# A change to a kernel

A Trainium2 kernel in raw Bass. Each change is traced through the code before it is run; then its result is given, and at the end why.

## The inputs

The reference program's inputs, by name, type and shape:

~~~text
x: float32 [12500, 256]
src: int32 [212500]
dst: int32 [212500]
edge_weight: float32 [212500]
L0_ffn_gamma: float32 [256]
L0_ffn_beta: float32 [256]
L0_ffn_Wr: float32 [256, 8]
L0_ffn_br: float32 [8]
L0_ffn_W1: float32 [8, 256, 512]
L0_ffn_b1: float32 [8, 512]
L0_ffn_W2: float32 [8, 512, 256]
L0_ffn_b2: float32 [8, 256]
~~~

## The kernel

This version passes the check below. Parts that the changes do not touch are left out, as marked.

~~~python
import numpy as np
import concourse.bass as bass
from concourse import mybir
from contextlib import ExitStack
F32 = mybir.dt.float32
F32R = mybir.dt.float32r
BF16 = mybir.dt.bfloat16
I32 = mybir.dt.int32
U32 = mybir.dt.uint32
ALU = mybir.AluOpType
ACT = mybir.ActivationFunctionType
AX = mybir.AxisListType
P = 128
N, D = 12500, 256
NEDGE = 212500
E, H = 8, 512
EPS = 1e-5
KD, KH = D // P, H // P
EROWS, ECOLS = 125, NEDGE // 125
EBLK = -(-ECOLS // P)
# ... lines 21 to 23 left out
ROW0 = 9
PICK = 8
ROUNDS = -(-EBLK * EROWS // PICK)
G = 7
TILES = -(-N // P)
GROUPS = TILES // G
PARTS = ((0, 4), (4, G))
PAIRS = [(s, min(s + 2, G)) for s in range(0, G, 2)]
NP = len(PAIRS)
LAST = N - (TILES - 1) * P
PAIR = 2 * P
NPAIR = (2 * N - E) // PAIR + E
CAP = (TILES + 2) * P
SPARE = 2
TABLE = NPAIR + 7
SLOTS = E * CAP + SPARE * P
META = 4
ROW = D + META
OUT_ROWS = N + PAIR
PIECES = E * KD
EARLY = 8
W2B = 2
BESIDE = GROUPS - 2
LATE = [(2, n) for n in range(BESIDE, PIECES)] + [(1, n) for n in range(EARLY, PIECES)]
LB = 5
ZB = 2
MB = 4
YB = 4
UN = 4
RZ = 3
TAIL = UN + NPAIR % UN
def wait_from(engine, sem, value):
    if not isinstance(value, int) or value > 0:
# ... lines 57 to 67 stand in the diff
PLACE_STEPS = 10
def experts(nc, engine, tile_expert, i):
    _, numbers = nc.values_load_multi_w_load_instructions(
        tile_expert[0:1, bass.ds(UN * i, 8)], engines=(engine.engine,), min_val=0, max_val=E - 1,
        skip_runtime_bounds_check_because="the table is cut off at the last expert")
    return numbers
class Steps:
    def __init__(self, engine, sem, start):
        self.engine, self.sem, self.start, self.n = engine, sem, start, 0
    def did(self, ins):
        ins.then_inc(self.sem, 1)
        self.n += 1
    def wait(self, apart=None):
        self.engine.wait_ge(self.sem, self.start + self.n)
        if apart is not None:
            self.engine.sem_inc(apart, 1)
    def then(self, ins):
        self.did(ins)
        self.wait()
def build(nc, x, src, dst, edge_weight, gamma, beta, Wr, br, W1, b1, W2, b2, out):
    ctx = ExitStack()
    with ctx:
        def sb(name, shape, dt):
            return ctx.enter_context(nc.sbuf_tensor(name, shape, dt))
        def sem(name):
            return ctx.enter_context(nc.semaphore(name))
        slots = nc.dram_tensor("slots", [SLOTS, ROW], F32, kind="Internal").ap()
# ... lines 95 to 100 left out
        onesb = sb("onesb", [P, P], BF16)
        before = sb("before", [P, P], BF16)
        iota_d = sb("iota_d", [P, D], F32)
# ... lines 104 to 128 left out
        wanted = sb("wanted", [P, PICK], U32)
# ... lines 130 to 135 left out
        n_max = sb("n_max", [1, 1], I32)
        bn6 = sb("bn6", [P, 2, G, 6], F32)
        mv = sb("mv", [P, 2, G, 2], F32)
        var_u = sb("var_u", [P, 2, G], F32)
# ... lines 140 to 163 stand in the diff
        tiles_f = sb("tiles_f", [P, E], F32)
        ends = sb("ends", [P, E], F32)
        jump = sb("jump", [P, E], F32)
# ... lines 167 to 174 stand in the diff
        wadd = sb("wadd", [P, 2], F32)
        b1T = sb("b1T", [P, E * KH], F32)
# ... lines 177 to 203 stand in the diff
        key_raw = raw[0]
# ... lines 205 to 217 stand in the diff
        zin = [sb(f"zin{i}", [P, 2, ROW], F32) for i in range(ZB)]
        xh = [sb(f"xh{i}", [P, KD * PAIR], F32R) for i in range(2)]
        xl = [sb(f"xl{i}", [P, KD * PAIR], F32R) for i in range(2)]
# ... lines 221 to 228 stand in the diff
        dve_passed = sem("dve_passed")
        pool_passed = sem("pool_passed")
        raw_in = [sem(f"raw_in{h}") for h in range(2)]
        small_in = sem("small_in")
# ... lines 233 to 253 left out
        stage2_in = [sem(f"stage2_in{i}") for i in range(W2B)]
        w2_high = sem("w2_high")
        w2_low = sem("w2_low")
        late_in = [sem(f"late_in{i}") for i in range(LB)]
# ... lines 258 to 266 left out
        x_in = [[sem(f"x_in{i}_{h}") for h in range(2)] for i in range(2)]
        x1_out = [sem(f"x1_out{h}") for h in range(2)]
# ... lines 269 to 282 left out
        place_step = sem("place_step")
        gap_ready = sem("gap_ready")
        egap_ready = sem("egap_ready")
        chosen_ready = sem("chosen_ready")
# ... lines 287 to 297 stand in the diff
        xh_ready = sem("xh_ready")
        xl_ready = sem("xl_ready")
        meta_step = sem("meta_step")
        yid_ready = sem("yid_ready")
        meta_ready = sem("meta_ready")
# ... lines 303 to 310 left out
        y_ready = sem("y_ready")
        y_out = [[sem(f"y_out{i}_{n}") for n in range(2)] for i in range(YB)]
        x_tiled = x[0:(TILES - 1) * P, :].rearrange("(n p) d -> p n d", p=P)
        out_tiled = out[0:(TILES - 1) * P, :].rearrange("(n p) d -> p n d", p=P)
        def load_edges(engine, a, i):
            rows = a.rearrange("(p c) -> p c", p=EROWS)
            for h, (left, right) in enumerate(EHALF):
                for lo, hi in EPARTS:
                    engine.dma_start(raw[i].bitcast(a.dtype)[lo:hi, left:right], rows[lo:hi, left:right]).then_inc(raw_in[h], 16)
        block = ctx.enter_context(nc.Block())
        @block.sync
        def _(sp):
# ... lines 323 to 328 left out
            def load_x(g, b, h, full=True):
                lo, hi = PARTS[h]
                if full or h == 0:
                    sp.dma_start(xg[b][:, lo:hi, :], x_tiled[:, bass.ds(g * G + lo, hi - lo), :]).then_inc(x_in[b][h], 16)
                else:
                    sp.dma_start(xg[b][:, lo:hi - 1, :], x_tiled[:, g * G + lo:g * G + hi - 1, :]).then_inc(x_in[b][h], 16)
                    sp.dma_start(xg[b][0:LAST, G - 1, :], x[(TILES - 1) * P:N, :]).then_inc(x_in[b][h], 16)
# ... lines 336 to 353 left out
            def load_late(m):
                b, (w, n) = m % LB, LATE[m]
                if m < W2B:
                    sp.wait_ge(w2_low, BESIDE - W2B + m + 1)
                elif m < LB:
                    sp.wait_ge(xT_mm, NP * GROUPS)
                else:
                    sp.wait_ge(late_low, m - LB + 1)
                    if LATE[m - LB][0] == 1:
                        sp.wait_ge(late_read, m - LB - (PIECES - BESIDE) + 1)
                if w == 2:
                    sp.dma_start(late[b].rearrange("p (k d) -> p k d", k=2), piece2(n)).then_inc(late_in[b], 16)
                else:
                    sp.dma_start(late[b], piece1(n)).then_inc(late_in[b], 16)
# ... lines 368 to 371 left out
            sp.wait_ge(block_turned, EBLK)
# ... lines 373 to 383 left out
            turn_over(GROUPS - 3, 1, full=False)
            load_w2(GROUPS - 4)
            turn_over(GROUPS - 2, 0, load=False)
            load_w2(GROUPS - 3)
            for m in range(LB):
                load_late(m)
            lo, hi = PARTS[1]
            sp.wait_ge(g_added, NP * GROUPS)
            sp.dma_start(out_tiled[:, (GROUPS - 1) * G:(GROUPS - 1) * G + lo, :], x1g[:, 0:lo, :]).then_inc(x1_out[0], 16)
            sp.dma_start(out_tiled[:, (GROUPS - 1) * G + lo:TILES - 1, :], x1g[:, lo:G - 1, :]).then_inc(x1_out[1], 16)
# ... lines 394 to 404 stand in the diff
                for h in range(2):
# ... lines 406 to 444 stand in the diff
            pool.wait_ge(s_const, 3)
            pool.affine_select(out=ident[:, :], in_=ident[:, :], compare_op=ALU.not_equal, fill=1.0,
                               base=0, pattern=[[-1, P]], channel_multiplier=1)
            pool.affine_select(out=before[:, :], in_=before[:, :], compare_op=ALU.is_gt, fill=0.0,
                               base=0, pattern=[[1, P]], channel_multiplier=-1)
            pool.memset(ones[:, :], 1.0)
            pool.iota(first_no[:, :], pattern=[[0, 1]], base=1 - ROW0 * ECOLS, channel_multiplier=1, allow_small_or_imprecise_dtypes=True)
# ... lines 452 to 461 left out
            pool.iota(tok[:, :], pattern=[[P, G]], base=0, channel_multiplier=1, allow_small_or_imprecise_dtypes=True).then_inc(s_const, 1)
            def low1(n):
                e, k = n // KD, n % KD
                wait_apart(pool, w1_high, n + 1, pool_passed)
                pool.tensor_tensor(w1l[:, e, k, :], stage[n], w1h[:, e, k, :].bitcast(F32), ALU.subtract).then_inc(w1_low, 1)
            def fetch(r):
                wait_apart(pool, wanted_ready, r + 1, pool_passed)
                for j in range(PICK):
                    pool.indirect_dma_start(pw[:, j:j + 1], None, edge_weight.rearrange("(n a) -> n a", a=1),
                                            bass.IndirectOffsetOnAxis(ap=wanted[:, j:j + 1], axis=0)).then_inc(weights_in, 16)
            fetch(0)
            pool.wait_ge(n_max_ready, 1)
            most = pool.value_load(n_max[0:1, 0:1], min_val=0, max_val=ECT)
            with pool.If(most > PICK):
                with pool.Fori(1, ROUNDS) as r:
# ... lines 477 to 482 stand in the diff
                wait_apart(pool, routed, g + 1, pool_passed)
                for s in range(G):
# ... lines 485 to 493 stand in the diff
                for c in range(YB):
                    if c != u and (c < u or not isinstance(i, int) or i > 0):
                        for n in range(2):
                            wait_apart(pool, y_out[c][n], 16 * (i if c < u else i - 1) + apart, pool_passed)
                wait_apart(pool, yid_ready, j + 1, pool_passed)
                for n in range(2):
                    wait_apart(pool, y_ready, 2 * j + n + 1, pool_passed)
                    pool.indirect_dma_start(out[:, :], bass.IndirectOffsetOnAxis(ap=yid[u % MB][:, n:n + 1], axis=0),
                                            ysb[u % YB][:, n, :], None, compute_op=ALU.add).then_inc(y_out[u % YB][n], 16)
            for h in range(2):
                pool.wait_ge(x1_out[h], 16 * (GROUPS + h))
            pool.wait_ge(filled, 16 * (E + 2))
# ... lines 506 to 509 left out
            with pool.Fori(2, NPAIR // UN) as i:
                for u in range(UN):
                    scatter_add(i, u)
            for u in range(NPAIR % UN):
                scatter_add(NPAIR // UN, u)
# ... lines 515 to 520 stand in the diff
                return bank[b][:, 0:n]
            pe.wait_ge(s_const, 4)
            for i in range(EBLK):
                if i % 7 == 0:
                    pe.wait_ge(keys_ready, i // 7 + 1)
                m = P if i < EBLK - 1 else ELAST
                nc.tensor.transpose(bank[i // 4][0:m, (i % 4) * P:(i % 4) * P + EROWS],
                                    key_raw[:, i * P:i * P + m], ident[0:EROWS, 0:EROWS]).then_inc(block_turned, 1)
            pe.wait_ge(block_out, 4)
            pe.wait_ge(wrg_ready, 1)
            for k in range(KD):
                last = nc.tensor.matmul(bank[6][:, 0:E], betb[:, k, :], wr[:, k, :], start=(k == 0), stop=(k == KD - 1))
            last.then_inc(lbias_mm, 1)
            def bias_columns(out_, w_, n):
                e, k = n // KD, n % KD
                for hb in range(KH):
                    at = E * KH * k + KH * e + hb
                    last = nc.tensor.matmul(out_[:, at:at + 1], w_[:, hb * P:(hb + 1) * P], bet[:, k:k + 1], start=True, stop=True)
                return last
            def bias(lo, hi):
                for n in range(lo, hi):
                    pe.wait_ge(stage_in[n], 16)
                    bias_columns(bank[7][:, 64:], stage[n], n).then_inc(w1_read, 1)
            def late_bias(lo, hi):
                for m in range(lo, hi):
                    if LATE[m][0] == 1:
                        pe.wait_ge(late_in[m % LB], 16 * (m // LB) + 16)
                        bias_columns(bank[6][:, 64:], late[m % LB], LATE[m][1]).then_inc(late_read, 1)
            bias(0, BIAS_FIRST)
            def pick_rows(r):
# ... lines 551 to 553 left out
                for q in range(2):
                    last = nc.tensor.matmul(bank[q], ones[:, :], diag_key[:, 4 * q:4 * q + 4, :].rearrange("p j n -> p (j n)"), start=True, stop=True)
                last.then_inc(rows_ready, 1)
            def product(turn_no, column):
                for j in range(PICK):
                    pe.wait_ge(hot_ready, PICK * turn_no + j + 1)
                    for m in range(KD):
                        last = nc.tensor.matmul(bank[4 + m][:, column:column + D], hot_s[j % 2][:, m * P:(m + 1) * P], hot_d[j % 2],
# ... lines 562 to 577 left out
            def turn(pair, source, target):
                for a, s in enumerate(range(*pair)):
                    for k in range(KD):
                        last = nc.tensor.transpose(target[:, a * D + k * P:a * D + (k + 1) * P], source[:, s, k * P:(k + 1) * P], ident[:, :])
                return last
            def turn_x(g, q):
# ... lines 584 to 586 left out
                turn(PAIRS[q], xn, bank[q % 2]).then_inc(xT_mm, 1)
            def edge_product(g, q):
                pe.wait_ge(xT_ready, NP * g + q + 1)
                wait_from(pe, g_added, used(g, q))
                for a in range(PAIRS[q][1] - PAIRS[q][0]):
                    for k in range(KD):
                        last = nc.tensor.matmul(bank[2 + q % 2][:, a * D:(a + 1) * D], xT[q % 2][:, a * D + k * P:a * D + (k + 1) * P], table[:, k, :],
                                                start=(k == 0), stop=(k == KD - 1))
                last.then_inc(g_ready, 1)
            def turn_z(g, q, b):
                pe.wait_ge(z_ready, G * g + PAIRS[q][1])
                turn(PAIRS[q], zg[b], bank[4 + q % 2]).then_inc(zT_mm, 1)
            def logits(g, q):
                pe.wait_ge(zT_ready, NP * g + q + 1)
                for a, s in enumerate(range(*PAIRS[q])):
                    for k in range(KD):
                        last = nc.tensor.matmul(bank[6][:, s * E:(s + 1) * E], zT[q % 2][:, a * D + k * P:a * D + (k + 1) * P], wrg[:, k, :],
                                                start=(k == 0), stop=(k == KD - 1))
                last.then_inc(logits_ready, 1)
# ... lines 606 to 611 left out
            def group(g, b, x_side=True, z_side=True, older=True):
# ... lines 613 to 617 left out
                    turn_x(g, 3)
                if older:
                    ranks(g - 2)
# ... lines 621 to 634 stand in the diff
            group(0, 0, z_side=False, older=False)
            group(1, 1, older=False)
            for g in range(2, GROUPS):
                group(g, g % 2)
            group(GROUPS, 0, x_side=False)
# ... lines 640 to 646 stand in the diff
            pe.wait_ge(w2_low, BESIDE)
            pe.wait_ge(late_low, len(LATE))
            def turn_pair(i, u):
                j, b = UN * i + u, u % 2
                pe.wait_ge(z_in[u % ZB], 16 * (UN // ZB) * i + 16 * (u // ZB) + 16)
                wait_from(pe, xl_ready, j - 1)
                for k in range(KD):
                    for n in range(2):
                        last = nc.tensor.transpose(bank[b][:, k * PAIR + n * P:k * PAIR + (n + 1) * P], zin[u % ZB][:, n, k * P:(k + 1) * P], ident[:, :])
                last.then_inc(zx_mm, 1)
            def up(i, u):
# ... lines 658 to 660 left out
                for q in range(2):
                    wait_from(pe, h_ready, 2 * (j - 2) + q + 1 if isinstance(i, int) else 2 * j + q - 3)
                    for m in range(2):
                        hb = 2 * q + m
                        for k in range(KD):
                            for w, xs in ((0, xh), (1, xh), (0, xl)):
                                last = nc.tensor.matmul(bank[2 + 2 * b + q][:, m * PAIR:(m + 1) * PAIR], w1s[b][:, w, k, hb * P:(hb + 1) * P],
                                                        xs[b][:, k * PAIR:(k + 1) * PAIR], start=(k == 0 and w == 0 and xs is xh),
                                                        stop=(k == KD - 1 and xs is xl))
                    last.then_inc(h_mm, 1)
# ... lines 671 to 709 left out
        def _(dve):
# ... lines 711 to 725 left out
            for k in range(KD):
                v.tensor_scalar(wrg[:, k, :], wr[:, k, :], gam[:, k:k + 1], None, ALU.mult)
                last = v.tensor_scalar(betb[:, k, :], ones[:, :], bet[:, k:k + 1], None, ALU.mult)
# ... lines 729 to 795 left out
            def pick_round(r, start, spare=None, second=None):
                first = spare is not None
# ... lines 798 to 885 left out
            def route(g, b, full=True):
                t = Steps(dve, route_step, ROUTE_STEPS * g)
                dve.wait_ge(logits_ready, NP * g + NP)
                t.did(v.tensor_tensor(lg[:, :, :], bank[6][:, 0:G * E].rearrange("p (s e) -> p s e", s=G), over_tiles(lbias[:, :]), ALU.add))
                yield
                for k, l in ((0, lg), (1, lg2)):
                    t.wait()
                    t.did(v.tensor_reduce(best[:, k, :], l[:, :, :], AX.X, ALU.max))
                    yield
                    t.wait()
                    t.did(v.tensor_tensor(tmp8[:, :, :], l[:, :, :], over_experts(best[:, k, :]), ALU.is_equal))
                    yield
                    t.wait()
                    t.did(v.tensor_tensor(tmp8[:, :, :], tmp8[:, :, :], over_tiles(first_e[:, :]), ALU.mult))
                    yield
                    t.wait()
                    t.did(v.tensor_reduce(which[:, k, :], tmp8[:, :, :], AX.X, ALU.max))
                    yield
                    t.wait()
                    t.did(v.tensor_tensor(oh[:, k, :, :], over_tiles(first_e[:, :]), over_experts(which[:, k, :]), ALU.is_equal))
                    yield
                    if k == 0:
                        t.wait()
                        t.did(v.scalar_tensor_tensor(out=lg2[:, :, :], in0=oh[:, 0, :, :], scalar=-3.0e38, in1=lg[:, :, :], op0=ALU.mult, op1=ALU.add))
                        yield
                v.tensor_tensor(gap[:, :], best[:, 1, :], best[:, 0, :], ALU.subtract).then_inc(gap_ready, 1)
                t.wait()
                by_tile = chosen[:, :, 1:G + 1].rearrange("p e s -> p s e")
                t.did(v.tensor_tensor(by_tile, oh[:, 0, :, :], oh[:, 1, :, :], ALU.add))
                if not full:
                    t.did(v.tensor_scalar(rowok[:, :], rowok[:, :], float(LAST), None, ALU.is_lt))
                    t.wait()
                    t.did(v.tensor_scalar(chosen[:, :, G], chosen[:, :, G], rowok[:, :], None, ALU.mult))
                yield
                t.wait(apart=dve_passed)
                v.tensor_tensor_scan(out=earlier[:, :, :].rearrange("p e s -> p (e s)"), data0=running[:, :, :].rearrange("p e s -> p (e s)"),
                                     data1=chosen[:, :, :].rearrange("p e s -> p (e s)"), initial=0.0, op0=ALU.mult, op1=ALU.add).then_inc(chosen_ready, 1)
                yield
                t.did(v.tensor_copy(zg[b][:, :, D], tok[:, :]))
                t.did(v.tensor_scalar(zg[b][:, :, D + 1], which[:, 0, :], -1.0, float(E), ALU.mult, ALU.add))
                t.wait()
                t.did(v.tensor_scalar(tok[:, :], tok[:, :], float(G * P), None, ALU.add))
                assert t.n == ROUTE_STEPS or not full, t.n
                yield
            def place(g, b):
                t = Steps(dve, place_step, PLACE_STEPS * g)
                dve.wait_ge(rank_ready, g + 1)
                t.did(v.tensor_tensor(rank[:, :, :], bank[7][:, 0:G * E].rearrange("p (e s) -> p s e", e=E), over_tiles(base_e[:, :]), ALU.add))
                t.did(v.tensor_copy(chosen[:, :, 0], earlier[:, :, G]))
                dve.wait_ge(egap_ready, g + 1)
                t.did(v.tensor_scalar(esum[:, :], egap[:, :], 1.0, None, ALU.add))
                yield
                t.wait()
                t.did(v.reciprocal(wtop[:, :], esum[:, :]))
                t.did(v.tensor_tensor(tmp8b[:, :, :], oh[:, 0, :, :], rank[:, :, :], ALU.mult))
                yield
                t.wait()
                t.did(v.tensor_copy(zg[b][:, :, D + 2], wtop[:, :]))
                t.did(v.tensor_tensor(wsec[:, :], egap[:, :], wtop[:, :], ALU.mult))
                with nc.allow_low_precision(reason="summed in float32, whole numbers below 2^24"):
                    t.did(v.tensor_reduce(pos[b][:, 0, :], tmp8b[:, :, :], AX.X, ALU.add))
                yield
                t.wait()
                t.did(v.tensor_tensor(zg[b][:, :, D + 3], wsec[:, :], wtop[:, :], ALU.subtract))
                t.did(v.tensor_tensor(tmp8b[:, :, :], oh[:, 1, :, :], rank[:, :, :], ALU.mult))
                yield
                t.wait()
                with nc.allow_low_precision(reason="summed in float32, whole numbers below 2^24"):
                    v.tensor_reduce(pos[b][:, 1, :], tmp8b[:, :, :], AX.X, ALU.add).then_inc(routed, 1)
                assert t.n == PLACE_STEPS, t.n
            def low_late(m):
                (w, n), a = LATE[m], late[m % LB]
                e, k = n // KD, n % KD
                dve.wait_ge(late_high, m + 1)
                if w == 2:
                    v.tensor_tensor(w2l[:, e, 2 * k:2 * k + 2, :], a.rearrange("p (k d) -> p k d", k=2),
                                    w2h[:, e, 2 * k:2 * k + 2, :].bitcast(F32), ALU.subtract).then_inc(late_low, 1)
                else:
                    v.scalar_tensor_tensor(out=w1l[:, e, k, :], in0=a, scalar=gam[:, k:k + 1], in1=w1h[:, e, k, :].bitcast(F32),
                                           op0=ALU.mult, op1=ALU.subtract).then_inc(late_low, 1)
# ... lines 966 to 973 stand in the diff
                    for _ in range(4):
                        fill(scales)
                for _ in places:
                    fill(scales)
                def add(q):
                    lo, hi = PAIRS[q]
                    if not first:
                        for h, part in enumerate(PARTS):
                            if lo == part[0]:
                                dve.wait_ge(x1_out[h], 16 * g)
                        dve.wait_ge(z_ready, G * (g - 1) + hi)
                    dve.wait_ge(g_ready, NP * g + q + 1)
                    v.tensor_tensor(x1g[:, lo:hi, :], bank[2 + q % 2][:, 0:(hi - lo) * D].rearrange("p (s d) -> p s d", d=D),
                                    xg[b][:, lo:hi, :], ALU.add).then_inc(g_added, 1)
# ... lines 988 to 1001 left out
                t.wait(apart=dve_passed)
# ... lines 1003 to 1006 left out
                t.wait()
# ... lines 1008 to 1013 left out
                t.wait()
# ... lines 1015 to 1017 left out
                for _ in router:
# ... lines 1019 to 1022 left out
                if g == GROUPS - 1:
                    low2(g - 2)
            group(0, 0, first=True)
            group(1, 1)
            for g in range(2, GROUPS - 2):
# ... lines 1028 to 1043 stand in the diff
            t.then(v.tensor_scalar(tiles_i[:, :], cnt_i[:, :], 8, None, ALU.arith_shift_right))
            t.then(v.tensor_copy(tiles_f[:, :], tiles_i[:, :]))
            t.did(v.tensor_tensor_scan(out=ends[:, :], data0=ones[:, 0:E], data1=tiles_f[:, :], initial=0.0, op0=ALU.mult, op1=ALU.add))
            t.did(v.tensor_scalar(jump[:, :], tiles_f[:, :], float(-PAIR), float(CAP), ALU.mult, ALU.add))
            t.then(v.tensor_scalar(tile_row[:, :], iota_d[:, 0:TABLE], float(PAIR), None, ALU.mult))
            for e in range(E):
                t.did(v.scalar_tensor_tensor(out=tile_e[:, :], in0=iota_d[:, 0:TABLE], scalar=ends[:, e:e + 1], in1=tile_e[:, :], op0=ALU.is_ge, op1=ALU.add))
                t.then(v.tensor_scalar(tmp_t[:, :], iota_d[:, 0:TABLE], ends[:, e:e + 1], jump[:, e:e + 1], ALU.is_ge, ALU.mult))
                t.then(v.tensor_tensor(tile_row[:, :], tile_row[:, :], tmp_t[:, :], ALU.add))
            v.tensor_scalar(tile_i[:, 0, :], tile_e[0:1, :], float(E - 1), None, ALU.min)
            v.tensor_scalar(tile_i[:, 1, :], tile_row[0:1, :], float(E * CAP), None, ALU.min).then_inc(tables_ready, 1)
            t = Steps(dve, turn_step, 0)
# ... lines 1056 to 1061 stand in the diff
                dve.wait_ge(z_in[b], 16 * (UN // ZB) * i + 16 * (u // ZB) + 16)
                wait_from(dve, y_ready, 2 * (j - MB + 1))
                wait_from(dve, meta_ready, j)
                v.scalar_tensor_tensor(out=wadd[:, :], in0=z[:, :, D + 1], scalar=tile_e[:, bass.ds(j, 1)], in1=z[:, :, D + 3],
                                       op0=ALU.not_equal, op1=ALU.mult).then_inc(meta_step, 1)
                v.tensor_copy(yrow[r][:, :], z[:, :, D]).then_inc(meta_step, 1)
                dve.wait_ge(meta_step, 2 * j + 2)
                v.tensor_tensor(ywt[r][:, :], wadd[:, :], z[:, :, D + 2], ALU.add).then_inc(meta_ready, 1)
            def y_rows(i, u):
                j, r = UN * i + u, u % MB
                for n in range(2):
                    wait_from(dve, y_out[u % MB][n], 16 * (i + u // UN))
                v.tensor_copy(yid[r][:, :], yrow[r][:, :]).then_inc(yid_ready, 1)
            def x_low(i, u):
                b = u % 2
                dve.wait_ge(xh_ready, UN * i + u + 1)
                v.tensor_tensor(xl[b][:, :], bank[b], xh[b][:, :].bitcast(F32), ALU.subtract).then_inc(xl_ready, 1)
            def w_stage(i, u, e):
                j, b = UN * i + u, u % 2
                wait_from(dve, h_mm, 2 * (j - 1))
                v.tensor_copy(w1s[b][:, :, :, :].rearrange("p w k h -> p (w k h)"), w1[:, bass.ds(e, 1), :, :, :].rearrange("p a w k h -> p (a w k h)")).then_inc(w_staged, 1)
            def h_low(i, u, q):
                j, b = UN * i + u, u % 2
                half = slice(q * 2 * PAIR, (q + 1) * 2 * PAIR)
                dve.wait_ge(hh_ready, 2 * j + q + 1)
# ... lines 1087 to 1095 stand in the diff
                    v.tensor_tensor(y, y, bank[6 + n][:, D:2 * D], ALU.add).then_inc(y_added, 1)
            def pair_step(i, u, es, left=UN):
                if left > 2:
                    x_low(i, u + 2)
# ... lines 1100 to 1108 left out
            for m in range(LB, len(LATE)):
# ... lines 1110 to 1113 left out
            half = EARLY // KD * KH
            for lo, hi, a in ((0, half, bank[7]), (half, E * KH, bank[6])):
                t.then(v.tensor_tensor(b1raw[:, lo:hi], a[:, 64 + lo:64 + hi], b1raw[:, lo:hi], ALU.add))
                last = v.tensor_tensor(b1T[:, lo:hi], a[:, 64 + E * KH + lo:64 + E * KH + hi], b1raw[:, lo:hi], ALU.add)
# ... lines 1118 to 1123 stand in the diff
            x_low(0, 0)
            x_low(0, 1)
            meta(0, 0)
            meta(0, 1)
# ... lines 1128 to 1132 left out
            with dve.Fori(1, NPAIR // UN - 1) as i:
# ... lines 1134 to 1140 left out
        def _(act):
# ... lines 1142 to 1144 left out
            act.wait_ge(s_const, 4)
# ... lines 1146 to 1148 left out
            for q in range(4):
                hi = min(4 * q + 4, EBLK)
                act.wait_ge(block_turned, hi)
                full = hi - 4 * q - (1 if q == 3 else 0)
# ... lines 1153 to 1186 left out
            def z_norm(g, s, b):
                nc.scalar.activation(zg[b][:, s, 0:D], x1g[:, s, :], ACT.Identity, scale=rs[:, 0, s:s + 1],
                                     bias=shift[:, 0, s:s + 1]).then_inc(z_ready, 1)
            def width(q):
                return (PAIRS[q][1] - PAIRS[q][0]) * D
            def x_copy(g, q):
                act.wait_ge(xT_mm, NP * g + q + 1)
                wait_from(act, g_ready, used(g, q))
                copy(xT[q % 2][:, 0:width(q)], bank[q % 2][:, 0:width(q)]).then_inc(xT_ready, 1)
            def z_copy(g, q):
                act.wait_ge(zT_mm, NP * g + q + 1)
                wait_from(act, logits_ready, used(g, q))
                copy(zT[q % 2][:, 0:width(q)], bank[4 + q % 2][:, 0:width(q)]).then_inc(zT_ready, 1)
# ... lines 1200 to 1202 left out
            def group(g, b, x_side=True, z_side=True, older=True):
# ... lines 1204 to 1215 left out
                    x_norm(g, 6, b)
                    x_copy(g, 2)
                if older:
# ... lines 1219 to 1235 stand in the diff
            for s in range(G):
                x_norm(0, s, 0)
            for n in range(BIAS_FIRST, EARLY):
                high1(n)
# ... lines 1240 to 1244 left out
            for g in range(2, GROUPS):
# ... lines 1246 to 1254 left out
            def x_high(i, u):
                j, b = UN * i + u, u % 2
                act.wait_ge(zx_mm, j + 1)
                wait_from(act, h_mm, 2 * (j - 1))
                copy(xh[b][:, :], bank[b]).then_inc(xh_ready, 1)
            def gelu(i, u, q, e):
# ... lines 1261 to 1263 left out
                for m in range(2):
                    hb = 2 * q + m
                    ins = nc.scalar.activation(hact[q][:, m * PAIR:(m + 1) * PAIR], bank[2 + 2 * b + q][:, m * PAIR:(m + 1) * PAIR], ACT.Gelu,
                                               bias=b1T[:, bass.ds(KH * e + hb, 1)])
                ins.then_inc(h_ready, 1)
            def h_high(i, u, q):
                j, b = UN * i + u, u % 2
                half = slice(q * 2 * PAIR, (q + 1) * 2 * PAIR)
                act.wait_ge(h_ready, 2 * j + q + 1)
                wait_from(act, y_mm, 2 * (j - 1))
                copy(hh[b][:, half], hact[q][:, :]).then_inc(hh_ready, 1)
            def y_scale(i, u):
                j, b = UN * i + u, u % 2
# ... lines 1277 to 1284 stand in the diff
                    h_high(i, u, q)
            def pair_step(i, u, es, left=UN):
                if left > 2:
                    x_high(i, u + 2)
                if not (isinstance(i, int) and i == 0 and u == 0):
                    y_scale(i, u - 1)
# ... lines 1291 to 1296 stand in the diff
            x_high(0, 1)
            hidden(0, 0, es[0])
            for u in range(UN):
                pair_step(0, u, es)
            with act.Fori(1, NPAIR // UN - 1) as i:
# ... lines 1302 to 1304 left out
            es = experts(nc, act, tile_i[:, 0, :], NPAIR // UN - 1)
# ... lines 1306 to 1310 left out
def kernel(**inputs):
# ... lines 1312 to 1315 left out
    for name in _INS:
        a = np.ascontiguousarray(inputs[name])
        arrays[f"in_{name}_dram"] = a
        args.append(nc.dram_tensor(f"in_{name}_dram", a.shape, mybir.dt.from_np(a.dtype), kind="ExternalInput").ap())
    args.append(nc.dram_tensor("out_0_dram", (OUT_ROWS, D), F32, kind="ExternalOutput").ap())
# ... lines 1321 to 1323 left out
~~~

## The check

Each version is built for the chip and then run in the instruction-level simulator with its race detector on. The run must end, and the outputs must be finite and agree with the reference within bounds. A version can fail by a data race, a semaphore race, a deadlock, NaN or inf, wrong values, a read of memory that it has not written, or a refusal by the build. The simulator fills memory that was never written with NaN and refuses most reads of bytes that still belong to an earlier tile. The race detector takes semaphore waits and drains, with what follows from them, as order. Queue order serves between TensorE's matmuls and transposes, except in the row-tile case below; on another engine it does not order a compute instruction's write after an earlier compute instruction's read, whatever the distance. It also counts as data races, when nothing orders them, two engines on one PSUM bank and 32-partition quadrant, reads included; two matmuls from different row tiles of one tiling mode into one bank and quadrant; and two Pool instructions in which different Q7 cores both read or both write the same 16 partitions, the cores being counted from each operand's start partition. A wait on an engine's compute instruction covers its earlier compute instructions. Most reads of SBUF or PSUM bytes last written under another tensor's name are refused, padding included.

## Change 1, to the kernel above

~~~diff
--- before.py
+++ after.py
@@ -57,11 +57,15 @@
         engine.wait_ge(sem, value)
 def used(g, q):
     return NP * g + max(q - 1, 0)
+def ring(g):
+    return g % RZ if g < GROUPS - 1 else RZ
 def wait_apart(engine, sem, value, apart):
     engine.wait_ge(sem, value)
     engine.sem_inc(apart, 1)
 BIAS_FIRST = 3
 PER_ROUND = 28
+LAST_SENDS = 16 * 2 * G
+SENT_BASE = LAST_SENDS * ((GROUPS - 1) // RZ)
 X_STEPS = 26
 STATS_STEPS = 26
 ROUTE_STEPS = 16
@@ -140,24 +144,18 @@
         rs_a = sb("rs_a", [P, 2, G], F32)
         rs = sb("rs", [P, 2, G], F32)
         shift = sb("shift", [P, 2, G], F32)
-        lg = sb("lg", [P, G, E], F32)
-        lg2 = sb("lg2", [P, G, E], F32)
-        tmp8 = sb("tmp8", [P, G, E], F32)
-        tmp8b = sb("tmp8b", [P, G, E], F32)
-        oh = sb("oh", [P, 2, G, E], F32)
         best = sb("best", [P, 2, G], F32)
         which = sb("which", [P, 2, G], F32)
         chosen = sb("chosen", [P, E, G + 1], BF16)
         earlier = sb("earlier", [P, E, G + 1], BF16)
         running = sb("running", [P, E, G + 1], BF16)
         rowok = sb("rowok", [P, 1], F32)
-        rank = sb("rank", [P, G, E], F32)
         gap = sb("gap", [P, G], F32)
         egap = sb("egap", [P, G], F32)
         esum = sb("esum", [P, G], F32)
         wtop = sb("wtop", [P, G], F32)
         wsec = sb("wsec", [P, G], F32)
-        pos = [sb(f"pos{i}", [P, 2, G], U32) for i in range(RZ)]
+        pos = [sb(f"pos{i}", [P, 2, G], U32) for i in range(RZ + 1)]
         cnt = sb("cnt", [P, E], F32)
         cnt_i = sb("cnt_i", [P, E], I32)
         tiles_i = sb("tiles_i", [P, E], I32)
@@ -167,8 +165,8 @@
         tile_e = sb("tile_e", [P, TABLE], F32)
         tile_i = sb("tile_i", [1, 2, TABLE], I32)
         turn_i = sb("turn_i", [1, TABLE], I32)
+        need_i = sb("need_i", [1, TABLE], I32)
         tail_i = sb("tail_i", [1, E], I32)
-        filler = sb("filler", [P, 2, ROW], F32)
         ywt = [sb(f"ywt{i}", [P, 2], F32) for i in range(MB)]
         yrow = [sb(f"yrow{i}", [P, 2], F32) for i in range(MB)]
         yid = [sb(f"yid{i}", [P, 2], U32) for i in range(MB)]
@@ -177,27 +175,34 @@
         def front(name, shape, dt):
             return front_ctx.enter_context(nc.sbuf_tensor(name, shape, dt))
         front_ctx = ExitStack()
+        XG = G * D
+        ECT = EBLK * EROWS
+        stage2_all = front("stage2_all", [P, W2B * H], F32)
+        arena_s = front("arena_s", [P, 2 * ECT], F32)
+        hots = front("hots", [P, 4 * D], F32)
+        lg = front("lg", [P, G, E], F32)
+        lg2 = front("lg2", [P, G, E], F32)
+        tmp8 = front("tmp8", [P, G, E], F32)
+        tmp8b = front("tmp8b", [P, G, E], F32)
+        rank = front("rank", [P, G, E], F32)
+        oh = front("oh", [P, 2, G, E], F32)
+        stage_more = front("stage_more", [P, H], F32)
+        arena_z = front("arena_z", [P, RZ * G * ROW], F32)
+        arena_x = front("arena_x", [P, 3 * XG], F32)
         table = front("table", [P, KD, D], F32)
-        stage2_all = front("stage2_all", [P, W2B * H], F32)
-        XG = G * D
-        arena_x = front("arena_x", [P, 3 * XG], F32)
-        arena_z = front("arena_z", [P, RZ * G * ROW], F32)
-        stage_more = front("stage_more", [P, H], F32)
-        hots = front("hots", [P, 4 * D], F32)
-        xg = [arena_x[:, b * XG:(b + 1) * XG].rearrange("p (s d) -> p s d", s=G) for b in range(2)]
-        xn = arena_x[:, 2 * XG:3 * XG].rearrange("p (s d) -> p s d", s=G)
+        xg = [arena_x[:, (2 - b) * XG:(3 - b) * XG].rearrange("p (s d) -> p s d", s=G) for b in range(2)]
+        xn = arena_x[:, 0:XG].rearrange("p (s d) -> p s d", s=G)
         stage2 = [stage2_all[:, i * H:(i + 1) * H] for i in range(W2B)]
         stage = [arena_z[:, G * ROW + i * H:G * ROW + (i + 1) * H] for i in range(EARLY - 1)] + [stage2[0]]
-        late = stage2 + [arena_x[:, 2 * XG + i * H:2 * XG + (i + 1) * H] for i in range(LB - W2B)]
+        late = stage2 + [arena_x[:, i * H:(i + 1) * H] for i in range(LB - W2B)]
         betb = arena_z[:, 2 * H:2 * H + KD * P].rearrange("p (k m) -> p k m", k=KD)
         table_id = stage_more.rearrange("p (k d) -> p k d", k=KD)
+        filler = hots[:, 0:2 * ROW].rearrange("p (n d) -> p n d", n=2)
         hot_s = [hots[:, i * D:(i + 1) * D] for i in range(2)]
         hot_d = [hots[:, (2 + i) * D:(3 + i) * D] for i in range(2)]
-        ECT = EBLK * EROWS
         place_raw = arena_z[0:EROWS, 0:ECOLS].bitcast(I32)
         diag_key = arena_z[:, 0:PICK * P].rearrange("p (j n) -> p j n", j=PICK)
         zg = [arena_z[:, b * G * ROW:(b + 1) * G * ROW].rearrange("p (s d) -> p s d", s=G) for b in range(RZ)]
-        arena_s = front("arena_s", [P, 2 * ECT], F32)
         score = arena_s[:, 0:ECT]
         junk = arena_s[:, ECT:2 * ECT]
         raw = [arena_x[0:EROWS, 0:ECOLS], arena_x[0:EROWS, ECOLS:2 * ECOLS]]
@@ -205,13 +210,17 @@
         diag_no = junk[:, 0:PICK * P].rearrange("p (j n) -> p j n", j=PICK)
         later = [junk[:, 0:PICK * P], arena_z[:, 0:PICK * P]]
         newer = junk[:, PICK * P:PICK * P + KD * D].bitcast(I32).rearrange("p (k d) -> p k d", k=KD)
-        counted = arena_x[:, 2 * XG:2 * XG + ECT]
+        counted = arena_x[:, 0:ECT]
         xT = [arena_s[:, 2 * i * D:2 * (i + 1) * D] for i in range(2)]
         zT = [arena_s[:, 4 * D:6 * D], stage_more[:, :]]
         x1g = arena_s[:, 6 * D:6 * D + XG].rearrange("p (s d) -> p s d", s=G)
         tile_row = arena_s[:, 0:TABLE]
         tmp_t = arena_s[:, TABLE:2 * TABLE]
         since = arena_s[0:1, 2 * TABLE:3 * TABLE]
+        need = arena_s[0:1, 3 * TABLE:4 * TABLE]
+        full_i = arena_s[0:1, 4 * TABLE:4 * TABLE + E].bitcast(I32)
+        full_f = arena_s[0:1, 4 * TABLE + E:4 * TABLE + 2 * E]
+        stop = arena_s[0:1, 4 * TABLE + 2 * E:4 * TABLE + 3 * E]
         front_ctx.close()
         w1s = [sb(f"w1s{i}", [P, 2, KD, H], F32R) for i in range(2)]
         b2all = sb("b2all", [P, E, D], F32)
@@ -221,8 +230,9 @@
         hact = [sb(f"hact{i}", [P, 2 * PAIR], F32) for i in range(2)]
         hh = [sb(f"hh{i}", [P, KH * PAIR], F32R) for i in range(2)]
         hl = [sb(f"hl{i}", [P, KH * PAIR], F32R) for i in range(2)]
-        ysum = [sb(f"ysum{i}", [P, 2 * D], F32) for i in range(2)]
         ysb = [sb(f"ysb{i}", [P, 2, D], F32) for i in range(YB)]
+        zlast = sb("zlast", [P, G * ROW], F32)
+        zg.append(zlast.rearrange("p (s d) -> p s d", s=G))
         psum = ctx.enter_context(nc.psum_tensor("psum", [P, 8, 512], F32))
         bank = [psum[:, i, :] for i in range(8)]
         s_const = sem("s_const")
@@ -287,11 +297,15 @@
         rank_ready = sem("rank_ready")
         routed = sem("routed")
         sent = [sem(f"sent{i}") for i in range(RZ)]
+        sent_last = sent[GROUPS % RZ - 1]
         count_mm = sem("count_mm")
         count_step = sem("count_step")
         tables_ready = sem("tables_ready")
         turn_step = sem("turn_step")
         turns_ready = sem("turns_ready")
+        need_step = sem("need_step")
+        needs_ready = sem("needs_ready")
+        filler_ready = sem("filler_ready")
         filled = sem("filled")
         z_in = [sem(f"z_in{i}") for i in range(ZB)]
         zx_mm = sem("zx_mm")
@@ -394,11 +408,11 @@
             sp.dma_start(out[(TILES - 1) * P:N, :], x1g[0:LAST, G - 1, :]).then_inc(x1_out[1], 16)
             for m in range(LB, len(LATE)):
                 load_late(m)
-            sp.wait_ge(s_const, 4)
+            sp.wait_ge(filler_ready, 2)
             sp.dma_start(out[N:OUT_ROWS, :].rearrange("(n p) d -> p n d", p=P), filler[:, :, 0:D]).then_inc(filled, 16)
             sp.dma_start(slots[E * CAP:SLOTS, :].rearrange("(n p) d -> p n d", p=P), filler[:, :, :]).then_inc(filled, 16)
             sp.wait_ge(tables_ready, 1)
-            for e in range(E):
+            for e in range(E // 2):
                 r = sp.value_load(tail_i[0:1, e:e + 1], min_val=0, max_val=E * CAP)
                 sp.dma_start(slots[bass.ds(r, PAIR), :].rearrange("(n p) d -> p n d", p=P), filler[:, :, :]).then_inc(filled, 16)
             for b in range(2):
@@ -406,39 +420,37 @@
                     sp.wait_ge(x_in[b][h], 16 * GROUPS // 2 + 16 * (b + h == 2))
             sp.wait_ge(filled, 16 * (E + 2))
             for b in range(RZ):
-                sp.wait_ge(sent[b], 16 * 2 * G * len(range(b, GROUPS, RZ)))
+                sp.wait_ge(sent[b], 16 * 2 * G * len(range(b, GROUPS - 1, RZ)))
             sp.wait_ge(late_low, len(LATE))
             sp.wait_ge(late_read, PIECES - EARLY)
             def pair_row(i, u):
                 return sp.value_load(tile_i[0:1, 1, bass.ds(UN * i + u, 1)], min_val=0, max_val=SLOTS - PAIR)
-            def load_z(r, u):
+            def load_z(i, u):
+                r = pair_row(i, u)
+                if not (isinstance(i, int) and i == 0 and u < ZB):
+                    sp.wait_ge(zx_mm, UN * i + u - ZB + 1)
+                    sp.wait_ge(meta_ready, UN * i + u - ZB + 1)
+                sp.wait_ge(sent_last, sp.value_load(need_i[0:1, bass.ds(UN * i + u, 1)], min_val=SENT_BASE, max_val=SENT_BASE + LAST_SENDS))
                 sp.dma_start(zin[u % ZB][:, :, :], slots[bass.ds(r, PAIR), :].rearrange("(p n) d -> p n d", n=2)).then_inc(z_in[u % ZB], 16)
             for h in range(2):
                 sp.wait_ge(x1_out[h], 16 * (GROUPS + h))
+            sp.wait_ge(needs_ready, 1)
             for u in range(ZB):
-                load_z(pair_row(0, u), u)
+                load_z(0, u)
             sp.dma_start(b2all[:, :, :], b2.rearrange("(a e) d -> a e d", a=1).to_broadcast([P, E, D])).then_inc(b2_in, 16)
-            def next_z(i, u):
-                r = pair_row(i, u)
-                sp.wait_ge(zx_mm, UN * i + u - ZB + 1)
-                sp.wait_ge(meta_ready, UN * i + u - ZB + 1)
-                load_z(r, u)
             for u in range(ZB, UN):
-                next_z(0, u)
+                load_z(0, u)
             with sp.Fori(1, NPAIR // UN) as i:
                 for u in range(UN):
-                    next_z(i, u)
+                    load_z(i, u)
             for u in range(NPAIR % UN):
-                next_z(NPAIR // UN, u)
+                load_z(NPAIR // UN, u)
         @block.gpsimd
         def _(pool):
             for i in range(EBLK):
                 lo, hi = i * P, min((i + 1) * P, ECOLS)
-                pool.iota(place_raw[:, lo:hi], pattern=[[0, hi - lo]], base=(ROW0 << 20) + (i << 16), channel_multiplier=1 << 20)
-            pool.memset(filler[:, :, 0:D], 0.0)
-            pool.memset(filler[:, :, D + 1:ROW], 0.0).then_inc(s_const, 1)
-            for n in range(2):
-                pool.iota(filler[:, n, D:D + 1], pattern=[[0, 1]], base=N + n * P, channel_multiplier=1, allow_small_or_imprecise_dtypes=True)
+                last = pool.iota(place_raw[:, lo:hi], pattern=[[0, hi - lo]], base=(ROW0 << 20) + (i << 16), channel_multiplier=1 << 20)
+            last.then_inc(s_const, 1)
             pool.memset(ident[:, :], 0.0).then_inc(s_const, 1)
             pool.memset(onesb[:, :], 1.0)
             pool.memset(before[:, :], 1.0).then_inc(s_const, 1)
@@ -477,6 +489,10 @@
                     with pool.If(most > PICK * r):
                         fetch(r)
             pool.wait_ge(table_ready, 1)
+            pool.memset(filler[:, :, 0:D], 0.0)
+            pool.memset(filler[:, :, D + 1:ROW], 0.0)
+            for n in range(2):
+                pool.iota(filler[:, n, D:D + 1], pattern=[[0, 1]], base=N + n * P, channel_multiplier=1, allow_small_or_imprecise_dtypes=True).then_inc(filler_ready, 1)
             for n in range(EARLY):
                 low1(n)
             def send(g, b, full=True):
@@ -485,9 +501,11 @@
                     n = P if full or s < G - 1 else LAST
                     for k in range(2):
                         pool.indirect_dma_start(slots[:, :], bass.IndirectOffsetOnAxis(ap=pos[b][0:n, k, s:s + 1], axis=0),
-                                                zg[b][0:n, s, :], None).then_inc(sent[b], 16)
-            for g in range(GROUPS):
-                send(g, g % RZ, full=(g < GROUPS - 1))
+                                                zg[b][0:n, s, :], None).then_inc(sent[b] if b < RZ else sent_last, 16)
+            for g in range(GROUPS - 1):
+                send(g, ring(g))
+            pool.wait_ge(sent_last, SENT_BASE)
+            send(GROUPS - 1, RZ, full=False)
             def scatter_add(i, u):
                 j = UN * i + u
                 apart = 16 if isinstance(i, int) and i < 2 else pool.value_load(turn_i[0:1, bass.ds(j, 1)], min_val=0, max_val=16)
@@ -515,6 +533,7 @@
             for c in range(YB):
                 for n in range(2):
                     pool.wait_ge(y_out[c][n], 16 * ((NPAIR - c + YB - 1) // YB))
+            pool.wait_ge(sent_last, SENT_BASE + LAST_SENDS)
         @block.tensor
         def _(pe):
             def wide(b, n):
@@ -621,14 +640,14 @@
                 if x_side:
                     edge_product(g, 1)
                 if z_side:
-                    turn_z(g - 1, 0, (g - 1) % RZ)
-                    turn_z(g - 1, 1, (g - 1) % RZ)
+                    turn_z(g - 1, 0, ring(g - 1))
+                    turn_z(g - 1, 1, ring(g - 1))
                     logits(g - 1, 0)
                 for q in range(2, NP):
                     if x_side:
                         edge_product(g, q)
                     if z_side:
-                        turn_z(g - 1, q, (g - 1) % RZ)
+                        turn_z(g - 1, q, ring(g - 1))
                         logits(g - 1, q - 1)
                 if z_side:
                     logits(g - 1, NP - 1)
@@ -640,7 +659,8 @@
             ranks(GROUPS - 1)
             late_bias(0, 2 * LB - 1)
             pe.wait_ge(routed, GROUPS)
-            nc.tensor.matmul(bank[6][:, 0:E], onesb[:, :], earlier[:, :, G], start=True, stop=True).then_inc(count_mm, 1)
+            nc.tensor.matmul(bank[6][:, 0:E], onesb[:, :], earlier[:, :, G], start=True, stop=True)
+            nc.tensor.matmul(bank[6][:, E:2 * E], onesb[:, :], earlier[:, :, 0], start=True, stop=True).then_inc(count_mm, 1)
             pe.wait_ge(tables_ready, 1)
             late_bias(2 * LB - 1, len(LATE))
             pe.wait_ge(w1_low, EARLY)
@@ -966,8 +986,8 @@
             def group(g, b, first=False, last=False, loads=1):
                 t = Steps(dve, stats_step, STATS_STEPS * g)
                 scales = iter(()) if last else second_scales if first else x_scales(g + 1, 1 - b, loads)
-                router = iter(()) if first else route(g - 1, (g - 1) % RZ)
-                places = iter(()) if g < 2 else place(g - 2, (g - 2) % RZ)
+                router = iter(()) if first else route(g - 1, ring(g - 1))
+                places = iter(()) if g < 2 else place(g - 2, ring(g - 2))
                 def fill(steps):
                     next(steps, None)
                 if not first:
@@ -1028,16 +1048,17 @@
                 group(g, g % 2)
             group(GROUPS - 2, 0, loads=2)
             group(GROUPS - 1, 1, last=True)
-            for _ in place(GROUPS - 2, (GROUPS - 2) % RZ):
+            for _ in place(GROUPS - 2, ring(GROUPS - 2)):
                 pass
             for m in range(LB):
                 low_late(m)
-            for _ in route(GROUPS - 1, (GROUPS - 1) % RZ, full=False):
+            for _ in route(GROUPS - 1, ring(GROUPS - 1), full=False):
                 pass
-            for _ in place(GROUPS - 1, (GROUPS - 1) % RZ):
+            for _ in place(GROUPS - 1, ring(GROUPS - 1)):
                 pass
             t = Steps(dve, count_step, 0)
             dve.wait_ge(count_mm, 1)
+            t.did(v.tensor_copy(full_i[:, :], bank[6][0:1, E:2 * E]))
             t.then(v.tensor_copy(cnt[:, :], bank[6][:, 0:E]))
             t.did(v.tensor_tensor(tail_i[:, :], cnt[0:1, :], base_e[0:1, :], ALU.add))
             t.then(v.tensor_scalar(cnt_i[:, :], cnt[:, :], float(PAIR - 1), None, ALU.add))
@@ -1056,6 +1077,16 @@
             t.then(v.scalar_tensor_tensor(out=since[:, :], in0=tile_e[0:1, :], scalar=float(-CAP), in1=tile_row[0:1, :], op0=ALU.mult, op1=ALU.add))
             t.then(v.scalar_tensor_tensor(out=since[:, :], in0=tile_e[0:1, :], scalar=float(E), in1=since[:, :], op0=ALU.is_lt, op1=ALU.mult))
             v.tensor_scalar(turn_i[:, :], since[:, :], float((YB - 1) * PAIR), 16.0, ALU.is_lt, ALU.mult).then_inc(turns_ready, 1)
+            t = Steps(dve, need_step, 0)
+            t.did(v.tensor_tensor(stop[:, :], ends[0:1, :], tiles_f[0:1, :], ALU.subtract))
+            t.did(v.tensor_scalar(need[:, :], tile_e[0:1, :], -1.0, None, ALU.mult))
+            t.wait()
+            t.then(v.tensor_scalar(full_i[:, :], full_i[:, :], 8, None, ALU.arith_shift_right))
+            t.then(v.tensor_copy(full_f[:, :], full_i[:, :]))
+            t.then(v.tensor_tensor(stop[:, :], stop[:, :], full_f[:, :], ALU.add))
+            for e in range(E):
+                t.then(v.scalar_tensor_tensor(out=need[:, :], in0=iota_d[0:1, 0:TABLE], scalar=stop[:, e:e + 1], in1=need[:, :], op0=ALU.is_ge, op1=ALU.add))
+            v.tensor_scalar(need_i[:, :], need[:, :], float(LAST_SENDS), float(SENT_BASE), ALU.mult, ALU.add).then_inc(needs_ready, 1)
             def meta(i, u):
                 j, b, r = UN * i + u, u % ZB, u % MB
                 z = zin[b]
@@ -1087,9 +1118,8 @@
                 v.tensor_tensor(hl[b][:, half], hact[q][:, :], hh[b][:, half].bitcast(F32), ALU.subtract).then_inc(hl_ready, 1)
             def y_bias(i, u, e):
                 j, b = UN * i + u, u % 2
-                wait_from(dve, y_ready, 2 * (j - 1))
                 for n in range(2):
-                    y = ysum[b][:, n * D:(n + 1) * D]
+                    y = ysb[u % YB][:, n, :]
                     dve.wait_ge(y_mm, 2 * j + n + 1)
                     v.tensor_tensor(y, bank[6 + n][:, 0:D], b2all[:, bass.ds(e, 1), :].rearrange("p a d -> p (a d)"), ALU.add).then_inc(y_first, 1)
                     dve.wait_ge(y_first, 2 * j + n + 1)
@@ -1118,6 +1148,8 @@
             last.then_inc(bias_ready, 1)
             dve.wait_ge(late_low, len(LATE))
             dve.wait_ge(tables_ready, 1)
+            for h in range(2):
+                dve.wait_ge(x1_out[h], 16 * (GROUPS + h))
             es = experts(nc, dve, tile_i[:, 0, :], 0)
             w_stage(0, 0, es[0])
             w_stage(0, 1, es[1])
@@ -1219,17 +1251,18 @@
                     exp_gap(g - 2)
                 if z_side:
                     act.wait_ge(z_scale_ready, g)
-                    wait_from(act, sent[(g - 1) % RZ], 16 * 2 * G * ((g - 1) // RZ))
+                    if g < GROUPS:
+                        wait_from(act, sent[ring(g - 1)], 16 * 2 * G * ((g - 1) // RZ))
                     for s in range(4):
-                        z_norm(g - 1, s, (g - 1) % RZ)
+                        z_norm(g - 1, s, ring(g - 1))
                     z_copy(g - 1, 0)
                 if x_side:
                     x_copy(g, 3)
                 if z_side:
-                    z_norm(g - 1, 4, (g - 1) % RZ)
-                    z_norm(g - 1, 5, (g - 1) % RZ)
+                    z_norm(g - 1, 4, ring(g - 1))
+                    z_norm(g - 1, 5, ring(g - 1))
                     z_copy(g - 1, 1)
-                    z_norm(g - 1, 6, (g - 1) % RZ)
+                    z_norm(g - 1, 6, ring(g - 1))
                     z_copy(g - 1, 2)
                     z_copy(g - 1, 3)
             act.wait_ge(x_scale_ready, 1)
@@ -1277,8 +1310,7 @@
                 act.wait_ge(meta_ready, j + 1)
                 for n in range(2):
                     act.wait_ge(y_added, 2 * j + n + 1)
-                    wait_from(act, y_out[u % YB][n], 16 * (i + u // UN))
-                    nc.scalar.activation(ysb[u % YB][:, n, :], ysum[b][:, n * D:(n + 1) * D], ACT.Copy, scale=ywt[u % MB][:, n:n + 1]).then_inc(y_ready, 1)
+                    nc.scalar.activation(ysb[u % YB][:, n, :], ysb[u % YB][:, n, :], ACT.Copy, scale=ywt[u % MB][:, n:n + 1]).then_inc(y_ready, 1)
             def hidden(i, u, e):
                 for q in range(2):
                     gelu(i, u, q, e)
@@ -1291,6 +1323,10 @@
                 if left > 1:
                     hidden(i, u + 1, es[u + 1])
             act.wait_ge(tables_ready, 1)
+            act.wait_ge(filler_ready, 2)
+            for e in range(E // 2, E):
+                r = act.value_load(tail_i[0:1, e:e + 1], min_val=0, max_val=E * CAP)
+                act.dma_start(slots[bass.ds(r, PAIR), :].rearrange("(n p) d -> p n d", p=P), filler[:, :, :]).then_inc(filled, 16)
             act.wait_ge(bias_ready, 1)
             es = experts(nc, act, tile_i[:, 0, :], 0)
             x_high(0, 0)
~~~

### Trace

1. The diff in order.
 - Constants: `ring(g)`, `LAST_SENDS = 16*2*G`, `SENT_BASE`.
 - Permanent buffers: `lg`, `lg2`, `tmp8`, `tmp8b`, `oh`, `rank` and `filler` move into the front area. `pos` gets a fourth entry, and `need_i` is new.
 - Front area: reordered. `xg`, `xn`, `late` and `counted` change places in `arena_x`, and `filler` becomes a view of `hots`. `need`, `full_i`, `full_f` and `stop` are views of `arena_s`.
 - Back area: `ysum` goes, `zlast` comes and is `zg[3]`.
 - Semaphores: `sent_last`, `need_step`, `needs_ready`, `filler_ready`.
 - SP: half the tail fills, a lower `sent[1]` wait, a data-dependent wait in `load_z`.
 - Pool: the filler is built later, group 13 is sent apart, and a final wait is added.
 - PE: ring indices and a second count matmul on bank 6.
 - DVE: `full_i`, the need table, `y_bias` into `ysb`, and `x1_out` waits.
 - ACT: no `sent` wait for group 13, in-place `y_scale`, and four tail fills.

2. Constants. TILES = 98, GROUPS = 14, RZ = 3. `ring(12)` = 0 and `ring(13)` = 3. `sent[GROUPS % RZ - 1]` is `sent[1]`. Ring 1 carries groups 1, 4, 7, 10, so 4*224 = 896 = SENT_BASE (224 * (13//3)). SP waits 5, 4 and 4 groups on the three semaphores, which matches groups 0 to 12.

3. Can group 13's increments meet the 896 waits? `pool.wait_ge(sent_last, SENT_BASE)` stands before `send(GROUPS - 1, RZ, full=False)`, so the first 896 come only from the four older groups. Full arrival is 896 + 14*16 = 1120, the exact total. Closed.

4. Which pairs may load before 1120? `earlier[:, :, 0]` is the carry into group 13. `place(12)` copies `earlier[:, :, G]` into `chosen[:, :, 0]` before `route(13)` scans. The ones matmul gives B_e, the rows of expert e before group 13; per-partition values are at most 98, exact in BF16. `stop[e]` = ends - tiles + floor(B_e/256). For pair j of expert x, every e < x has stop[e] <= ends[e] <= j and contributes 1, cancelling -tile_e = -x. Later experts contribute 0, and x itself contributes 1 from the pair holding row B_x on. Past the last expert, 8 - 8 = 0 and the row is spare. So `need` is 0 or 1 and `need_i` is 896 or 1120, inside the load's bounds. The initial value of `tile_e` and the body of `ranks` are left out. The printed use of `tile_e` in `since` fits a zero start.

5. Count matmuls. Both are complete groups with start set, on columns 0:8 and 8:16 of bank 6. The Trainium skill's PSUM page says that a first matmul clears bits and not data, so the first result survives. DVE reads after `count_mm`, carried by the second matmul, and PE then waits on `tables_ready`. No bank overlap in time.

6. Need-table hazards. TABLE = 112, so `need` is elements 336:448, `full_i` 448:456, `full_f` 456:464 and `stop` 464:472; all disjoint. `full_i` is written before `t.then(... cnt ...)`, whose wait covers it. Each dependent operation follows a `then` or a `wait`. `w_stage` later overwrites `need`, but the `t.then` calls for `b1raw` come between and their waits cover the `need_i` read. Closed.

7. Overlay in bytes from the common base.
 - Front: stage2_all 0-4096, arena_s to 18096, hots to 22192, router tiles to 23760, stage_more to 25808, arena_z to 47648, arena_x to 69152, table to 71200.
 - Back: w1s to 16384, b2all to 24576, zin to 28736, xh to 32832, xl to 36928, hact to 41024, hh to 49216, hl to 57408, ysb to 65600, zlast to 72880.
 Padding shifts these by a few bytes at most.

8. `zlast` lies on the end of `xg[0]` and on `table`. Is `table` still read when group 13's z is written? DVE waits on g_ready 56 to add group 13, and `z_scale_ready` 14 follows from that, so PE's last `edge_product` is over. `xg[0]` last held group 12. PE, ACT and DVE all come after, and no load follows into it. `zlast` overlaps no other back tensor, so pair work may run beside its sends.

9. `w1s` lies on `x1g`, bytes 10240-17408. Its output DMA must be done: the new DVE waits are 16*14 and 16*15. Half 1 gets 13 + 2 increments, so both totals are right. `b2all` covers x1g's end, `filler` and the router tiles. SP waits on `x1_out`, `filled` 160 and `needs_ready` first, and the last covers DVE's earlier reads. `zin`, `xh` and `hact` lie on zg[0..2], whose sends SP waited for.

10. `counted` now lies on elements 0:1750 of `arena_x`, over `raw[0]` and 50 columns of `raw[1]`. Is it written while `key_raw` is still being transposed? The lines that use it are left out. An ACT copy of block q there would write 500q to 500(q+1) after PE had read to 512(q+1), which would be harmless, but the lines are unseen. `xg[1]` starts at 1792, past it. The `arena_x` part of `late` stays inside `xn`, and its first loads wait on `xT_mm`.

11. Filler. Pool writes it after `table_ready`, when the `hots` products should be consumed; the incrementing line is left out. Both iotas increment, and SP and ACT wait for 2, which covers the memsets. SP does 2 + 4 DMAs and ACT does 4, giving 160. Tail rows start at each expert's count, so they are disjoint from sent rows. `s_const` still reaches 4: last iota, ident, before, tok.

12. Does ACT's fill make a cycle? It needs `tables_ready` and `filler_ready`; neither waits on SP's `filled`. SP's late loads precede its fills, and DVE's `needs_ready` needs nothing from ACT's fills. No cycle.

13. `ysb` in place. `y_bias(j)` overwrites what scatter j-4 read. ACT's `y_out` wait is gone and `y_bias` has none. DVE's `y_rows(j)` waits on `y_out[u % MB][n]` at 16*(i + u//UN), the same slot since MB = YB = 4. With i = 25, u = 4 that is slot 0 at 416, which is 26 scatters. This orders the write if `y_rows(j)` stands before `y_bias(j)`; the body of `pair_step` is left out. Scatter j itself needs `yid_ready`, so the semaphore cannot overrun. The dropped `y_ready` wait guarded only the two-deep `ysum`. ACT scales after `y_added` with equal input and output patterns.

14. Space. Permanent buffers lose 3648 bytes and gain about 504. The peak goes from 69696 to 72880, up 3184. Net growth is about 40 bytes; the total cannot be formed from the printed lines.

15. Weighing. No printed line yields a fault. The riskiest new access is a pair load beside group 13's sends, closed by `sp.wait_ge(sent_last, ...need_i...)`. Residual risks are the unseen order of `y_rows` before `y_bias` and the unseen use of `counted`, both of which would be data races. The forecast is a pass.

Verdict before the run: it passes the check (chance of passing: 76 in 100).

### Result

The version passed the check.

## Why change 1 passed

A near version failed with a semaphore race:

~~~text
SemaphoreRace: SP (I-9177) waits for semaphore $181 sent_last >= 16, which can be met by Pool (I-1291) (incremented it to 16) and also by Pool (I-1330) (incremented it to 224): on hardware the wait may pass after either.
~~~

From that version to this one:

~~~diff
--- before.py
+++ after.py
@@ -66,4 +66,5 @@
 PER_ROUND = 28
 LAST_SENDS = 16 * 2 * G
+SENT_BASE = LAST_SENDS * ((GROUPS - 1) // RZ)
 X_STEPS = 26
 STATS_STEPS = 26
@@ -297,5 +298,5 @@
         routed = sem("routed")
         sent = [sem(f"sent{i}") for i in range(RZ)]
-        sent_last = sem("sent_last")
+        sent_last = sent[GROUPS % RZ - 1]
         count_mm = sem("count_mm")
         count_step = sem("count_step")
@@ -430,5 +431,5 @@
                     sp.wait_ge(zx_mm, UN * i + u - ZB + 1)
                     sp.wait_ge(meta_ready, UN * i + u - ZB + 1)
-                sp.wait_ge(sent_last, sp.value_load(need_i[0:1, bass.ds(UN * i + u, 1)], min_val=16, max_val=LAST_SENDS))
+                sp.wait_ge(sent_last, sp.value_load(need_i[0:1, bass.ds(UN * i + u, 1)], min_val=SENT_BASE, max_val=SENT_BASE + LAST_SENDS))
                 sp.dma_start(zin[u % ZB][:, :, :], slots[bass.ds(r, PAIR), :].rearrange("(p n) d -> p n d", n=2)).then_inc(z_in[u % ZB], 16)
             for h in range(2):
@@ -502,6 +503,8 @@
                         pool.indirect_dma_start(slots[:, :], bass.IndirectOffsetOnAxis(ap=pos[b][0:n, k, s:s + 1], axis=0),
                                                 zg[b][0:n, s, :], None).then_inc(sent[b] if b < RZ else sent_last, 16)
-            for g in range(GROUPS):
-                send(g, ring(g), full=(g < GROUPS - 1))
+            for g in range(GROUPS - 1):
+                send(g, ring(g))
+            pool.wait_ge(sent_last, SENT_BASE)
+            send(GROUPS - 1, RZ, full=False)
             def scatter_add(i, u):
                 j = UN * i + u
@@ -531,5 +534,5 @@
                 for n in range(2):
                     pool.wait_ge(y_out[c][n], 16 * ((NPAIR - c + YB - 1) // YB))
-            pool.wait_ge(sent_last, LAST_SENDS)
+            pool.wait_ge(sent_last, SENT_BASE + LAST_SENDS)
         @block.tensor
         def _(pe):
@@ -1084,5 +1087,5 @@
             for e in range(E):
                 t.then(v.scalar_tensor_tensor(out=need[:, :], in0=iota_d[0:1, 0:TABLE], scalar=stop[:, e:e + 1], in1=need[:, :], op0=ALU.is_ge, op1=ALU.add))
-            v.tensor_scalar(need_i[:, :], need[:, :], float(LAST_SENDS - 16), 16.0, ALU.mult, ALU.add).then_inc(needs_ready, 1)
+            v.tensor_scalar(need_i[:, :], need[:, :], float(LAST_SENDS), float(SENT_BASE), ALU.mult, ALU.add).then_inc(needs_ready, 1)
             def meta(i, u):
                 j, b, r = UN * i + u, u % ZB, u % MB
~~~

The easiest place to break was the wait SP loads from `need_i` while group 13's sends are in flight. The near version had a separate `sent_last` and gave pairs that need nothing from group 13 the value 16 (`float(LAST_SENDS - 16), 16.0`). All 14 sends of that group could be in flight together. The message shows SP waiting for 16, which I-1291 (to 16) or I-1330 (to 224) could meet. The rule behind the message, for DMAs in flight on one semaphore: a wait is refused when an increment that it did not count is ordered neither after the wait nor after the increments that it counted. The Trainium skill's DMA page gives the reason: engines finish independently, so in-flight DMAs on one semaphore fill each other's count.

This version sets `sent_last = sent[GROUPS % RZ - 1]`, which is `sent[1]`. Groups 1, 4, 7 and 10 bring it to 4 * 224 = 896. `pool.wait_ge(sent_last, SENT_BASE)` stands before `send(GROUPS - 1, RZ, full=False)`, so only those older groups can meet 896. The other value, 1120, is the whole total. `need_i` holds only these two, because `need` is 0 or 1, so no wait falls part-way through group 13. In the near version the low value meant "no rows of group 13 needed", so that early pass likely harmed no data; no chip run shows it.

The trace in hindsight. The forecast was right. Step 3 decided it, with step 4: Pool's wait at 896 keeps group 13's increments away, and `need` yields only 896 or 1120. Recounts agree: 896 + 14 * 16 = 1120, `filled` 160, `x1_out` 14 and 15 increments, peak 72880 bytes, net growth 40. Steps 4, 10, 11 and 13 leaned on left-out lines: the start value of `tile_e`, the use of `counted` over `raw[0]`, the increment of `table_ready`, and `y_rows` before `y_bias`. The pass settles these for the checker, and also the unformed space total of step 14.

To carry over. When a wait value is loaded at run time and several DMAs increment that semaphore in flight, check that every value it can take is either the final total, or one past which each increment is ordered after the wait or after the increments that it counted, as it is when the issuer waited for that total before sending more. A small "nothing needed" value inside the in-flight range, without such an order, is a semaphore race to the checker.
